# A change to a kernel

A Trainium2 kernel in Tile for eight cores. Each change is traced through the code before it is run; then its result is given, and at the end why.

## The inputs

From the reference program:

~~~python
kernel_name = 'mk_seq_preln_d1_jaxref_r4_ac9fea'
~~~

The reference program's inputs, by name, type and shape, before any split over the cores:

~~~text
L0_attn_hidden: bfloat16 [4, 1024, 256]
L0_attn_Wq: bfloat16 [256, 256]
L0_attn_Wk: bfloat16 [256, 256]
L0_attn_Wv: bfloat16 [256, 256]
L0_attn_Wo: bfloat16 [256, 256]
L0_ffn_gate_w: bfloat16 [8, 256]
L0_ffn_lb_bias: bfloat16 [8]
L0_ffn_expert_gate_w: bfloat16 [8, 128, 256]
L0_ffn_expert_up_w: bfloat16 [8, 128, 256]
L0_ffn_expert_down_w: bfloat16 [8, 256, 128]
L0_ffn_shared_gate_w: bfloat16 [256, 256]
L0_ffn_shared_up_w: bfloat16 [256, 256]
L0_ffn_shared_down_w: bfloat16 [256, 256]
~~~

## The kernel

This version passes the check below.

~~~python
import numpy as np
import concourse.bass as bass
import concourse.tile as tile
from concourse import mybir
from concourse.libnrt import (
    PhysicalAddress,
    get_dma_mask_from_physical,
    logical_to_physical_core_id,
)
BF = mybir.dt.bfloat16
F32 = mybir.dt.float32
F16 = mybir.dt.float16
F32R = mybir.dt.float32r
ACT = mybir.ActivationFunctionType
ALU = mybir.AluOpType
AX = mybir.AxisListType
GROUPS = [list(range(8))]
EPS = 1e-5
BIG = 1.0e30
SHIFT = 9.0
def input_shard_spec():
    r8 = ("core_a", "core_b", "hbm")
    return {
        "L0_ffn_expert_gate_w": (r8, None, None),
        "L0_ffn_expert_up_w": (r8, None, None),
        "L0_ffn_expert_down_w": (r8, None, None),
        "L0_ffn_shared_gate_w": (r8, None),
        "L0_ffn_shared_up_w": (r8, None),
        "L0_ffn_shared_down_w": (r8, None),
    }
def _consts():
    p = np.arange(128)[:, None]
    q = np.arange(64)[None, :]
    own = (p >= 64) & (p - 64 <= q)
    win = own | ((p < 64) & (p > q))
    par = ((np.arange(128) // 16) % 2)[:, None]
    full = np.concatenate([np.eye(128), np.ones((128, 128)), 1.0 - par, par], 1)
    bias = lambda ok: np.where(ok, -4.0 * SHIFT, -BIG)
    first = np.stack([np.concatenate([bias(own), bias(win)], 1), np.concatenate([bias(win)] * 2, 1)])
    addend = np.concatenate([np.eye(128), bias(win), bias(win)], 1)
    n = np.arange(128) + 1
    cap = np.full((2, 128, 4), 2.0 ** 14)
    cap[0, :, 0] = np.where(n == 1, 2.0 ** 23, np.where(n < 4, 2.0 ** 17, np.where(n < 64, 2.0 ** 15, 2.0 ** 14)))
    k = np.arange(192)[None, :]
    wide = np.where((k > p) & (k <= p + 64), 0.0, -BIG)
    return full.astype(np.float16), first, addend, (1.0 / cap).reshape(256, 4).astype(np.float32), wide
def kernel(tc, ins, outs):
    import ml_dtypes
    nc = tc.nc
    out = outs[0][:, :, :].flatten_outer_dims()
    x_d = ins["L0_attn_hidden"][:, :, :].flatten_outer_dims()
    full, first, addend, cap, wide = _consts()
    NCON = full.shape[1]
    i_d = nc.inline_tensor(addend.astype(ml_dtypes.bfloat16), name="itab")
    c_d = nc.inline_tensor(full, name="ctab")
    f_d = nc.inline_tensor(first.reshape(256, 128).astype(ml_dtypes.bfloat16), name="ftab")
    h_d = nc.inline_tensor(cap, name="captab")
    w_d = nc.inline_tensor(wide.astype(ml_dtypes.bfloat16), name="widetab")
    from contextlib import ExitStack
    es = ExitStack()
    with es:
        sb = es.enter_context(tc.sbuf_pool(name="sb", bufs=1))
        wk2 = es.enter_context(tc.sbuf_pool(name="wk2", bufs=2))
        main = es.enter_context(ExitStack())
        ps = main.enter_context(tc.psum_pool(name="ps", bufs=1))
        def bank(tag, shape, dt, name):
            return ps.tile(shape, dt, tag=tag, bufs={"s": 4, "n": 2, "tp": 1, "y": 1}[tag], name=name)
        PE, AC, DV = mybir.EngineType.PE, mybir.EngineType.Activation, mybir.EngineType.DVE
        main.enter_context(tc.manual_schedule(engines={PE, AC, DV}))
        sp_pid = nc.sync.partition_id()
        half = nc.sync.snap(sp_pid % 2)
        xt = sb.tile([128, 5, 256], BF, name="xt")
        con = sb.tile([128, NCON], F16, name="con")
        cb = sb.tile([128, 256], BF, name="cb")
        m0 = sb.tile([128, 128], BF, name="m0")
        wraw = sb.tile([128, 4, 2, 256], BF, name="wraw")
        eg = sb.tile([128, 256], BF, name="eg")
        eu = sb.tile([128, 256], BF, name="eu")
        ed = sb.tile([128, 2, 128], BF, name="ed")
        s4 = sb.tile([32, 3, 256], BF, name="s4")
        gw = sb.tile([8, 256], BF, name="gw")
        lb = sb.tile([128, 8], BF, name="lb")
        cap_t = sb.tile([128, 4], F32, name="cap_t")
        zz = sb.tile([128, 512], BF, name="zz")
        nc.vector.memset(zz[:], 0.0)
        nc.gpsimd.memset(xt[0:64, 0, :], 0.0)
        def load_w(eng, i, n):
            eng.dma_start(out=wraw[:, i, :, :], in_=ins[n][:, :].rearrange("(m p) d -> p m d", p=128))
        nc.sync.dma_start(
            out=xt[:, 1:5, :],
            in_=x_d[bass.ds(sp_pid * 512, 512), :].rearrange("(t p) d -> p t d", p=128),
        )
        nc.sync.dma_start(out=xt[64:128, 0, :], in_=x_d[bass.ds(sp_pid // 2 * 1024 + half * 448, 64), :])
        nc.scalar.dma_start(out=cb[:], in_=i_d[:, :])
        load_w(nc.scalar, 1, "L0_attn_Wk")
        load_w(nc.scalar, 0, "L0_attn_Wq")
        nc.gpsimd.dma_start(out=con[:], in_=c_d[:, :])
        load_w(nc.gpsimd, 2, "L0_attn_Wv")
        nc.gpsimd.dma_start(out=eg[:], in_=ins["L0_ffn_expert_gate_w"][0])
        nc.gpsimd.dma_start(out=eu[:], in_=ins["L0_ffn_expert_up_w"][0])
        nc.gpsimd.dma_start(
            out=ed[:], in_=ins["L0_ffn_expert_down_w"][0].rearrange("(m p) i -> p m i", p=128)
        )
        for i, n in enumerate(["L0_ffn_shared_gate_w", "L0_ffn_shared_up_w", "L0_ffn_shared_down_w"]):
            nc.sync.dma_start(out=s4[:, i, :], in_=ins[n][:, :])
        nc.sync.dma_start(out=m0[:], in_=f_d[bass.ds(half * 128, 128), :])
        nc.sync.dma_start(out=gw[:], in_=ins["L0_ffn_gate_w"][:, :])
        load_w(nc.sync, 3, "L0_attn_Wo")
        nc.gpsimd.dma_start(out=lb[:], in_=ins["L0_ffn_lb_bias"][:].partition_broadcast(128))
        nc.sync.dma_start(out=cap_t[:], in_=h_d[bass.ds(half * 128, 128), :])
        idb = cb[:, 0:128]
        idh = con[:, 0:128]
        ones = con[:, 128:256]
        epsT = sb.tile([128, 1], F32, name="epsT")
        nc.vector.memset(epsT[:], EPS)
        nc.scalar.preload_act_table_set("natural_log_exp_and_others")
        eo = sb.tile([128, 2], F32, name="eo")
        VW = sb.tile([128, 8, 16, 17], F16, name="VW")
        def warm(n):
            pz = bank("y", [128, 512], F32, "pz")
            for w in range(n):
                nc.tensor.matmul(pz[:], zz[:, 0:128], zz[:], start=(w == 0), stop=(w == n - 1))
        st1 = sb.tile([128, 5, 6], F32, name="st1")
        mv1 = sb.tile([128, 5, 2], F32, name="mv1")
        ln1 = sb.tile([128, 5], F32, name="ln1")
        rs1 = sb.tile([128, 5], F32, name="rs1")
        nm1 = sb.tile([128, 5], F32, name="nm1")
        xh = sb.tile([128, 5, 256], F16, name="xh")
        xT = sb.tile([128, 2, 512], BF, name="xT")
        wT = sb.tile([128, 4, 2, 256], BF, name="wT")
        pay = sb.tile([128, 960], BF, name="pay")
        allw = sb.tile([128, 8, 960], BF, name="allw")
        def turn_w(i, tag="s"):
            pt = bank(tag, [128, 2, 256], BF, "pt")
            for m in range(2):
                for k in range(2):
                    nc.tensor.transpose(
                        pt[:, k, m * 128:(m + 1) * 128], wraw[:, i, m, k * 128:(k + 1) * 128], idb
                    )
            return pt
        onerow = sb.tile([1, 128], F32, name="onerow")
        nc.vector.memset(onerow[:], 1.0)
        warm(8)
        for s in (1, 2, 3, 4, 0):
            nc.vector.bn_stats(st1[:, s, :], xt[:, s, :])
        for s in (1, 2, 3, 4, 0):
            nc.vector.bn_aggr(mv1[:, s, :], st1[:, s, :])
        for i in (1, 0, 2):
            pt = turn_w(i)
            nc.scalar.copy(wT[:, i, :, :], pt[:])
        px = bank("tp", [128, 2, 512], BF, "px")
        for k in range(2):
            for s in range(4):
                nc.tensor.transpose(px[:, k, s * 128:(s + 1) * 128], xt[:, s + 1, k * 128:(k + 1) * 128], idb)
        nc.vector.tensor_copy(xT[:], px[:])
        warm(2)
        nc.scalar.activation(ln1[:], mv1[:, :, 1], ACT.Ln, bias=epsT[:])
        nc.scalar.activation(rs1[:], ln1[:], ACT.Exp, scale=-0.5)
        nc.vector.scalar_tensor_tensor(nm1[:], mv1[:, :, 0], -1.0, rs1[:], ALU.mult, ALU.mult)
        for s in (1, 2, 0):
            nc.vector.tensor_scalar(
                xh[:, s, :], xt[:, s, :], mv1[:, s, 0:1], rs1[:, s:s + 1], ALU.subtract, ALU.mult
            )
        for s in (3, 4):
            nc.scalar.activation(
                xh[:, s, :], xt[:, s, :], ACT.Identity, bias=nm1[:, s:s + 1], scale=rs1[:, s:s + 1]
            )
        def share_weights():
            pp = bank("tp", [128, 960], BF, "pp")
            for k in range(2):
                nc.tensor.transpose(pp[:, k * 128:(k + 1) * 128], eg[:, k * 128:(k + 1) * 128], idb)
                nc.tensor.transpose(pp[:, 256 + k * 128:256 + (k + 1) * 128], eu[:, k * 128:(k + 1) * 128], idb)
                nc.tensor.transpose(pp[:, 512 + k * 128:512 + (k + 1) * 128], ed[:, k, :], idb)
            for k in range(2):
                for i in range(3):
                    nc.tensor.transpose(
                        pp[:, 768 + i * 64 + k * 32:768 + i * 64 + (k + 1) * 32],
                        s4[:, i, k * 128:(k + 1) * 128],
                        idb[0:32, 0:32],
                    )
            return pp
        def send_weights(pp):
            nc.vector.tensor_copy(pay[:], pp[:])
            with tc.collective(replica_groups=GROUPS, shared_outs=[allw[:]], sems=1) as cc:
                (wsem,) = cc.sems
                inc = cc.remote_dma_broadcast_einops(
                    allw[:], pay[:], remote_sem=wsem, repeat="R p f -> S p R f"
                )
                cc.wait_inc(wsem, inc, acquire=[allw[:]])
            shw = sb.tile([128, 4, 8, 32], BF, name="shw")
            nc.gpsimd.tensor_copy(
                shw[:].rearrange("p i r s -> p r i s"),
                allw[:, :, 768:896].rearrange("p r (i s) -> p r i s", i=4),
            )
            return shw
        pp = share_weights()
        xhT = sb.tile([128, 2, 640], F16, name="xhT")
        pxa = bank("n", [128, 2, 384], F16, "pxa")
        pxb = bank("n", [128, 2, 256], F16, "pxb")
        for s in (1, 2, 0, 3, 4):
            for k in range(2):
                dst = pxa[:, k, s * 128:(s + 1) * 128] if s < 3 else pxb[:, k, (s - 3) * 128:(s - 2) * 128]
                nc.tensor.transpose(dst, xh[:, s, k * 128:(k + 1) * 128], idh)
        pto = turn_w(3)
        nc.vector.tensor_copy(xhT[:, :, 64:384], pxa[:, :, 64:384])
        nc.scalar.copy(xhT[:, :, 384:640], pxb[:])
        nc.vector.tensor_copy(eo[:], con[:, 256:258])
        nc.vector.tensor_copy(wT[:, 3, :, :], pto[:])
        KT = [sb.tile([128, 2, 320], F32R, name="KT%d" % g) for g in range(2)]
        QT = [sb.tile([128, 2, 2, 4, 64], F32R, name="QT%d" % g) for g in range(2)]
        def project_qk(dst, i, lo, n):
            for t in range(2):
                for k in range(2):
                    nc.tensor.matmul(
                        dst[:, t, :], wT[:, i, k, t * 128:(t + 1) * 128], xhT[:, k, lo:lo + n],
                        start=(k == 0), stop=(k == 1),
                    )
        def split_q(eng, g, o, pq):
            src, dst = pq[:].rearrange("p t (b q) -> p t b q", b=4), QT[g][:, :, o, :, :]
            if eng is nc.scalar:
                eng.activation(dst, src, ACT.Copy, scale=eo[:, o:o + 1])
            else:
                eng.tensor_scalar(dst, src, eo[:, o:o + 1], None, ALU.mult)
        pq = bank("s", [128, 2, 256], F32, "pq")
        pkh = bank("y", [128, 2, 64], F32, "pkh")
        pk = bank("s", [128, 2, 256], F32, "pk")
        project_qk(pq, 0, 128, 256)
        project_qk(pkh, 1, 64, 64)
        project_qk(pk, 1, 128, 256)
        split_q(nc.scalar, 0, 0, pq)
        nc.vector.tensor_copy(KT[0][:, :, 0:64], pkh[:])
        split_q(nc.vector, 0, 1, pq)
        shw = send_weights(pp)
        nc.scalar.copy(KT[0][:, :, 64:320], pk[:])
        nc.vector.tensor_copy(KT[1][:, :, 0:64], KT[0][:, :, 256:320])
        def values(c, vec):
            pv = bank("n", [128, 2, 256], F32, "pv")
            for b in range(2):
                w = 2 * c + b
                for k in range(2):
                    nc.tensor.matmul(
                        pv[:, b, :], xhT[:, k, 64 + w * 64:192 + w * 64], wT[:, 2, k, :],
                        start=(k == 0), stop=(k == 1),
                    )
            pv4 = pv[:].rearrange("p b (h d) -> p (b h) d", h=16)
            vw = VW[:, 2 * c:2 * c + 2, :, 0:16].rearrange("p b h d -> p (b h) d")
            if vec:
                nc.vector.tensor_copy(vw, pv4)
            else:
                nc.scalar.copy(vw, pv4)
        gwT = sb.tile([128, 2, 8], BF, name="gwT")
        gwo = sb.tile([128, 2, 8], F16, name="gwo")
        sgw = sb.tile([128, 8], F32, name="sgw")
        def router_weights():
            pg = bank("tp", [128, 2, 8], BF, "pg")
            for k in range(2):
                nc.tensor.transpose(pg[:, k, :], gw[:, k * 128:(k + 1) * 128], idb[0:8, 0:8])
            nc.vector.tensor_copy(gwT[:], pg[:])
        def router_weights_b():
            po = bank("tp", [128, 4, 8], F32, "po")
            for d in range(2):
                for k in range(2):
                    nc.tensor.matmul(
                        po[:, d, :], wraw[:, 3, k, d * 128:(d + 1) * 128], gwT[:, k, :],
                        start=(k == 0), stop=(k == 1),
                    )
            for k in range(2):
                nc.tensor.matmul(po[:, 2, :], ones, gwT[:, k, :], start=(k == 0), stop=(k == 1))
            nc.vector.tensor_copy(gwo[:], po[:, 0:2, :])
            nc.vector.tensor_copy(sgw[:], po[:, 2, :])
        x1 = sb.tile([128, 4, 256], F32, name="x1")
        x2T = sb.tile([128, 2, 512], F16, name="x2T")
        nl = sb.tile([128, 4, 8], F32, name="nl")
        en = sb.tile([128, 4, 8], F32, name="en")
        sc = sb.tile([128, 4, 8], F32, name="sc")
        m8 = sb.tile([128, 4, 8], F32, name="m8")
        rp = sb.tile([128, 4, 8], F32, name="rp")
        den = sb.tile([128, 4, 1], F32, name="den")
        cat = sb.tile([128, 4, 2, 8], F16, name="cat")
        uns = sb.tile([128, 4, 8], BF, name="uns")
        rec = sb.tile([128, 4, 16], F32, name="rec")
        mv2 = sb.tile([128, 4, 2], F32, name="mv2")
        rs2 = sb.tile([128, 4], F32, name="rs2")
        an, aT, xh2, pys = {}, {}, {}, {}
        def scores(c):
            mk = (m0[:] if c == 0 else cb[:, 128:256]).unsqueeze(1).to_broadcast([128, 4, 128])
            S = [bank("s", [128, 2, 2, 2, 64], F32, "pS") for j in range(4)]
            for pS in S:
                nc.tensor.matmul(
                    pS[:].rearrange("p o t b q -> p (o t) (b q)"), idb, mk, start=True, stop=False
                )
            for t in range(2):
                for b in range(2):
                    w = c % 2 * 2 + b
                    for j in range(4):
                        rows = slice(32 * j, 32 * j + 32)
                        nc.tensor.matmul(
                            S[j][:, :, t, b, :], KT[c // 2][rows, t, w * 64:w * 64 + 128],
                            QT[c // 2][rows, t, :, w, :],
                            start=False, stop=(t == 1 and b == 1),
                        )
            return S
        def exps(S, js):
            out = []
            for j in js:
                pm = wk2.tile([128, 2, 2, 2, 64], F16, tag="M%d" % j, bufs=4, name="pm")
                nc.scalar.activation(pm[:], S[j][:], ACT.Exp, scale=0.25)
                out.append(pm)
            return out
        def weigh(c, P):
            nd = bank("n", [128, 16, 17], F32, "nd")
            for j in range(4):
                for t in range(2):
                    for o in range(2):
                        for b in range(2):
                            h = 8 * t + 2 * j + o
                            nc.tensor.matmul(
                                nd[64 * b:64 * b + 64, h, :], P[j][:, o, t, b, :], VW[:, 2 * c + b, h, :],
                                start=True, stop=True, tile_position=(0, 64 * b),
                            )
            nc.vector.reciprocal(rec[:, c, :], nd[:, 0:16, 16])
            an[c] = wk2.tile([128, 16, 16], F16, name="an")
            nc.vector.tensor_tensor(
                an[c][:], nd[:, 0:16, 0:16], rec[:, c, :].unsqueeze(2).to_broadcast([128, 16, 16]), ALU.mult
            )
        def turn_a(c, eng):
            tp = bank("tp", [128, 2, 128], F16, "tpa")
            for k in range(2):
                nc.tensor.transpose(
                    tp[:, k, :], an[c][:].rearrange("p h d -> p (h d)")[:, k * 128:(k + 1) * 128], idh
                )
            aT[c] = wk2.tile([128, 2, 128], F16, name="aT")
            (nc.scalar.copy if eng is nc.scalar else eng.tensor_copy)(aT[c][:], tp[:])
        def project(c):
            py = bank("s" if c else "y", [128, 264], F32, "py")
            y = py[:, 0:256]
            pys[c] = y
            for k in range(2):
                nc.tensor.matmul(
                    y[:, k * 128:(k + 1) * 128], xT[:, k, c * 128:(c + 1) * 128], idb,
                    start=(k == 0), stop=False,
                )
            for t in range(2):
                nc.tensor.matmul(y, aT[c][:, t, :], wT[:, 3, t, :], start=False, stop=(t == 1))
            lg = py[:, 256:264]
            for k in range(2):
                nc.tensor.matmul(
                    lg, xT[:, k, c * 128:(c + 1) * 128], gwT[:, k, :], start=(k == 0), stop=False
                )
            for t in range(2):
                nc.tensor.matmul(lg, aT[c][:, t, :], gwo[:, t, :], start=False, stop=(t == 1))
            st2 = wk2.tile([128, 6], F32, name="st2")
            nc.vector.bn_stats(st2[:], y)
            nc.vector.bn_aggr(mv2[:, c, :], st2[:])
            nc.vector.scalar_tensor_tensor(nl[:, c, :], sgw[:], mv2[:, c, 0:1], lg, ALU.mult, ALU.subtract)
        def norm_a(c):
            ln2 = wk2.tile([128, 1], F32, name="ln2")
            nc.scalar.activation(ln2[:], mv2[:, c, 1:2], ACT.Ln, bias=epsT[:])
            nc.scalar.activation(rs2[:, c:c + 1], ln2[:], ACT.Exp, scale=-0.5)
        def norm_b(c):
            xh2[c] = wk2.tile([128, 256], F16, name="xh2")
            nc.vector.tensor_scalar(
                xh2[c][:], pys[c], mv2[:, c, 0:1], rs2[:, c:c + 1], ALU.subtract, ALU.mult
            )
            nc.vector.scalar_tensor_tensor(nl[:, c, :], nl[:, c, :], rs2[:, c:c + 1], lb[:], ALU.mult, ALU.subtract)
        def keep(c):
            nc.scalar.copy(x1[:, c, :], pys[c])
        def route():
            nc.vector.tensor_scalar_add(en[:], en[:], 1.0)
            nc.vector.reciprocal(sc[:], en[:])
            for c in range(4):
                nc.vector.max(m8[:, c, :], sc[:, c, :])
            nc.vector.scalar_tensor_tensor(den[:], m8[:, :, 0:1], 1e-8, m8[:, :, 1:2], ALU.add, ALU.add)
            nc.vector.memset(m8[:, :, 2:8], -1.0)
            for c in range(4):
                nc.vector.match_replace(rp[:, c, :], m8[:, c, :], sc[:, c, :], -2.0)
            nc.vector.reciprocal(den[:], den[:])
            nc.vector.tensor_scalar(uns[:], rp[:], -2.0, -BIG, ALU.not_equal, ALU.mult)
            nc.vector.tensor_scalar(cat[:, :, 1, :], rp[:], -2.0, None, ALU.is_equal)
            nc.vector.tensor_tensor(sc[:], sc[:], den[:].to_broadcast([128, 4, 8]), ALU.mult)
            nc.vector.tensor_tensor(cat[:, :, 0, :], sc[:], cat[:, :, 1, :], ALU.mult)
        def turn_x2(c, vec=False):
            px2 = bank("y", [128, 2, 128], F16, "px2")
            for k in range(2):
                nc.tensor.transpose(px2[:, k, :], xh2[c][:, k * 128:(k + 1) * 128], idh)
            if vec:
                nc.vector.tensor_copy(x2T[:, :, c * 128:(c + 1) * 128], px2[:])
            else:
                nc.scalar.copy(x2T[:, :, c * 128:(c + 1) * 128], px2[:])
        hT = sb.tile([128, 10, 512], BF, name="hT")
        def ffn_banks(i):
            return bank("s", [128, 512], F32, "pgt"), bank("nny"[i % 3], [128, 512], F32, "put")
        def gate_up(i, pgt, put, lo=0, hi=512, parts="gu", src=None):
            masked = i >= 2 and src is None
            src = x2T if src is None else src
            for k in range(2) if "g" in parts else ():
                wg = shw[:, k, 4 * i:4 * i + 4, :] if i < 2 else allw[:, i - 2, k * 128:(k + 1) * 128]
                nc.tensor.matmul(
                    pgt[:, lo:hi], wg, src[:, k, lo:hi], start=(k == 0), stop=(k == 1 and not masked)
                )
            for k in range(2) if "u" in parts else ():
                wu = (
                    shw[:, 2 + k, 4 * i:4 * i + 4, :] if i < 2
                    else allw[:, i - 2, 256 + k * 128:256 + (k + 1) * 128]
                )
                nc.tensor.matmul(put[:, lo:hi], wu, src[:, k, lo:hi], start=(k == 0), stop=(k == 1))
        def silu(i, pgt):
            if i >= 2:
                for c in range(4):
                    nc.tensor.matmul(
                        pgt[:, c * 128:(c + 1) * 128], uns[:, c, i - 2:i - 1].to_broadcast([128, 128]), idb,
                        start=False, stop=(c == 3),
                    )
            sg = wk2.tile([128, 512], BF, name="sg")
            nc.scalar.activation(sg[:], pgt[:], ACT.Silu)
            return sg
        def times_up(i, put, sg):
            if i < 2:
                nc.vector.tensor_tensor(hT[:, i, :], put[:], sg[:], ALU.mult)
            else:
                nc.vector.scalar_tensor_tensor(
                    hT[:, i, :], sg[:], wm[:, i - 2:i - 1], put[:], ALU.mult, ALU.mult
                )
        wm = sb.tile([128, 8], F32, name="wm")
        def stats():
            pst = bank("tp", [1, 17], F32, "pst")
            for c in range(4):
                nc.tensor.matmul(pst[:, 0:16], ones[:, 0:1], cat[:, c, :, :], start=(c == 0), stop=(c == 3))
            nc.tensor.matmul(pst[:, 16:17], ones[:, 0:1], safe[:], start=True, stop=True)
            mys = sb.tile([1, 17], F32, name="mys")
            alls = sb.tile([1, 8, 17], F32, name="alls")
            nc.vector.tensor_copy(mys[:], pst[:])
            with tc.collective(replica_groups=GROUPS, shared_outs=[alls[:]], sems=1) as cc:
                (ssem,) = cc.sems
                inc = cc.remote_dma_broadcast_einops(
                    alls[:], mys[:], remote_sem=ssem, repeat="R p f -> S p R f"
                )
                cc.wait_inc(ssem, inc, acquire=[alls[:]])
            return alls
        def mean_weights(alls):
            tot = sb.tile([1, 17], F32, name="tot")
            nc.vector.tensor_reduce(tot[:], alls[:].rearrange("p r f -> p f r"), AX.X, ALU.add)
            cnt = sb.tile([1, 8], F32, name="cnt")
            nc.vector.tensor_scalar_max(cnt[:], tot[:, 8:16], 1.0)
            nc.vector.reciprocal(cnt[:], cnt[:])
            nc.vector.tensor_tensor(cnt[:], tot[:, 0:8], cnt[:], ALU.mult)
            pw = bank("tp", [128, 8], F32, "pw")
            nc.tensor.matmul(pw[:], onerow[:], cnt[:], start=True, stop=True)
            nc.vector.tensor_copy(wm[:], pw[:])
            nc.vector.tensor_scalar(flag[:], tot[:, 16:17], 65536.0, None, ALU.not_equal)
        flag = sb.tile([1, 1], mybir.dt.int32, name="flag")
        safe = sb.tile([128, 1], F16, name="safe")
        def check_rows():
            low = sb.tile([128, 4, 16], F32, name="low")
            fit = sb.tile([128, 4, 16], F32, name="fit")
            nc.gpsimd.tensor_scalar(low[:], rec[:], 2.0 ** -23, None, ALU.is_ge)
            nc.gpsimd.tensor_tensor(fit[:], rec[:], cap_t[:].unsqueeze(2).to_broadcast([128, 4, 16]), ALU.mult)
            nc.gpsimd.tensor_scalar(fit[:], fit[:], 1.0, None, ALU.is_le)
            nc.gpsimd.tensor_tensor(fit[:], fit[:], low[:], ALU.mult)
            nc.gpsimd.tensor_tensor(low[:, 0:2, :], fit[:, 0:2, :], fit[:, 2:4, :], ALU.add)
            w = 16
            nc.gpsimd.tensor_tensor(fit[:, 0, :], low[:, 0, :], low[:, 1, :], ALU.add)
            while w > 2:
                w //= 2
                nc.gpsimd.tensor_tensor(fit[:, 0, 0:w], fit[:, 0, 0:w], fit[:, 0, w:2 * w], ALU.add)
            nc.gpsimd.tensor_tensor(safe[:], fit[:, 0, 0:1], fit[:, 0, 1:2], ALU.add)
        P = {}
        S = scores(0)
        P[0] = exps(S, range(4))
        S = scores(1)
        pq = bank("y", [128, 2, 256], F32, "pq")
        pk = bank("n", [128, 2, 256], F32, "pk")
        project_qk(pq, 0, 384, 256)
        project_qk(pk, 1, 384, 256)
        P[1] = exps(S, (0, 1))
        nc.scalar.copy(KT[1][:, :, 64:320], pk[:])
        P[1] += exps(S, (2, 3))
        nc.vector.tensor_copy(VW[:, :, :, 16], ones)
        split_q(nc.vector, 1, 0, pq)
        split_q(nc.vector, 1, 1, pq)
        values(0, True)
        S = scores(2)
        weigh(0, P[0])
        P[2] = exps(S, range(4))
        values(1, False)
        S = scores(3)
        P[3] = exps(S, range(4))
        turn_a(0, nc.vector)
        weigh(1, P[1])
        router_weights()
        values(2, False)
        router_weights_b()
        project(0)
        turn_a(1, nc.scalar)
        norm_a(0)
        weigh(2, P[2])
        norm_b(0)
        keep(0)
        values(3, False)
        project(1)
        turn_a(2, nc.scalar)
        norm_a(1)
        weigh(3, P[3])
        check_rows()
        keep(1)
        project(2)
        turn_a(3, nc.scalar)
        norm_a(2)
        norm_b(1)
        turn_x2(0)
        g0 = ffn_banks(0)
        g1 = ffn_banks(1)
        gate_up(0, *g0, 0, 128)
        project(3)
        norm_a(3)
        turn_x2(1)
        gate_up(1, *g1, 0, 128)
        gate_up(0, *g0, 128, 256)
        norm_b(2)
        norm_b(3)
        turn_x2(2)
        gate_up(1, *g1, 128, 256)
        gate_up(0, *g0, 256, 384)
        gate_up(1, *g1, 256, 384)
        turn_x2(3, True)
        nc.scalar.activation(en[:], nl[:], ACT.Exp)
        keep(2)
        keep(3)
        route()
        gate_up(0, *g0, 384, 512)
        gate_up(1, *g1, 384, 512)
        g = ffn_banks(2)
        gate_up(2, *g, parts="g")
        times_up(0, g0[1], silu(0, g0[0]))
        times_up(1, g1[1], silu(1, g1[0]))
        alls = stats()
        gate_up(2, *g, parts="u")
        g = {2: g, 3: ffn_banks(3)}
        gate_up(3, *g[3])
        for i in range(2, 10):
            if i == 6:
                unsafe = nc.values_load(flag[0:1, 0:1], min_val=0, max_val=1)
            sg = silu(i, g[i][0])
            if i < 8:
                g[i + 2] = ffn_banks(i + 2)
                gate_up(i + 2, *g[i + 2])
            if i == 2:
                mean_weights(alls)
            times_up(i, g[i][1], sg)
        ob = sb.tile([128, 4, 256], BF, name="ob")
        go = sb.tile([128, 8, 4, 256], BF, name="go")
        pd = [bank("s", [128, 256], F32, "pd") for c in range(4)]
        def down(c, i):
            rhs = allw[:, :, 896 + i * 32:896 + (i + 1) * 32] if i < 2 else allw[:, i - 2, 512:768]
            nc.tensor.matmul(
                pd[c][:], hT[:, i, c * 128:(c + 1) * 128], rhs, start=(i == 0), stop=(i == 9)
            )
        for c in (0, 1):
            for i in range(9):
                down(c, i)
        for c in range(4):
            for i in range(9 if c < 2 else 0, 10):
                down(c, i)
            nc.vector.tensor_tensor(ob[:, c, :], pd[c][:], x1[:, c, :], ALU.add)
        o4 = out.rearrange("(r c p) d -> p r c d", p=128, c=4)
        with tc.collective(replica_groups=GROUPS, shared_outs=[go[:]], sems=4) as cc:
            for arm in tc.SwitchCoreId([mybir.EngineType.Pool, mybir.EngineType.SP, mybir.EngineType.Activation], n=256):
                rank = arm.logical % 8
                root = logical_to_physical_core_id(arm.logical - rank, arm.node_id_4)
                pa = PhysicalAddress.from_phys(root, node_id=arm.node_id_4)
                if rank == 0:
                    cc.wait_entry_barrier(synchronizes=[go[:]])
                    for c in range(4):
                        total = 0
                        for r in range(1, 8):
                            src = logical_to_physical_core_id(arm.logical + r, arm.node_id_4)
                            total += bin(get_dma_mask_from_physical(src, root)).count("1")
                        cc.wait_inc(cc.sems[c], total, acquire=[go[:, :, c, :]], block_collective=False)
                        nc.scalar.dma_start(out=o4[:, 0, c, :], in_=ob[:, c, :])
                        nc.sync.dma_start(out=o4[:, 1:8, c, :], in_=go[:, 1:8, c, :])
                else:
                    for c in range(4):
                        cc.remote_dma(
                            go[:, rank, c, :], ob[:, c, :], remote_sem=cc.sems[c],
                            pid=pa.pnc, routing_id=pa.rid,
                            dma_engine_mask=get_dma_mask_from_physical(arm.pa.phys, root),
                        )
        main.close()
        with tc.If(unsafe != 0), tc.sbuf_pool(name="fs", bufs=1) as fs, tc.sbuf_pool(
            name="fw", bufs=1
        ) as fw, tc.psum_pool(name="fp", bufs=2) as fp:
            ew = nc.vector
            w32 = fs.tile([128, 4, 2, 256], F32, name="w32")
            ew.tensor_copy(w32[:], wT[:])
            id32 = fs.tile([128, 128], F32, name="id32")
            ew.tensor_copy(id32[:], idb)
            gw32 = fs.tile([128, 2, 8], F32, name="gw32")
            ew.tensor_copy(gw32[:], gwT[:])
            lb32 = fs.tile([128, 8], F32, name="lb32")
            ew.tensor_copy(lb32[:], lb[:])
            one32 = fs.tile([128, 1], F32, name="one32")
            ew.memset(one32[:], 1.0)
            win = fs.tile([128, 192], BF, name="win")
            nc.sync.dma_start(out=win[:], in_=w_d[:, :])
            wmask = fs.tile([128, 192], F32, name="wmask")
            ew.tensor_copy(wmask[:], win[:])
            xkT = fs.tile([128, 2, 192], F32, name="xkT")
            ew.memset(xkT[:], 0.0)
            x1all = fs.tile([128, 32, 256], F32, name="x1all")
            x2all = fs.tile([128, 32, 256], F16, name="x2all")
            selall = fs.tile([128, 32, 8], F32, name="selall")
            ftot = fs.tile([1, 16], F32, name="ftot")
            ew.memset(ftot[:], 0.0)
            def fbank(shape, dt, tag):
                return fp.tile(shape, dt, tag=tag, name="f" + tag)
            def layernorm(dst, src):
                st = fw.tile([128, 6], F32, name="fst")
                mv = fw.tile([128, 2], F32, name="fmv")
                rs = fw.tile([128, 1], F32, name="frs")
                ew.bn_stats(st[:], src)
                ew.bn_aggr(mv[:], st[:])
                nc.scalar.activation(rs[:], mv[:, 1:2], ACT.Ln, bias=epsT[:])
                nc.scalar.activation(rs[:], rs[:], ACT.Exp, scale=-0.5)
                ew.tensor_scalar(dst, src, mv[:, 0:1], rs[:], ALU.subtract, ALU.mult)
            def turn(dst, src):
                pt = fbank([128, 2, 128], F32, "a")
                for k in range(2):
                    nc.tensor.transpose(pt[:, k, :], src[:, k * 128:(k + 1) * 128], id32[:])
                ew.tensor_copy(dst, pt[:])
            def attend(i):
                fx = fw.tile([128, 256], BF, name="fx")
                nc.sync.dma_start(out=fx[:], in_=x_d[bass.ds(i * 128, 128), :])
                fh = fw.tile([128, 256], F32, name="fh")
                layernorm(fh[:], fx[:])
                turn(xkT[:, :, 64:192], fh[:])
                fq = fw.tile([128, 2, 2, 128], F32, name="fq")
                fk = fw.tile([128, 2, 192], F32, name="fk")
                for t in range(2):
                    pq = fbank([128, 128], F32, "b")
                    pk = fbank([128, 192], F32, "c")
                    for k in range(2):
                        nc.tensor.matmul(
                            pq[:], w32[:, 0, k, t * 128:(t + 1) * 128], xkT[:, k, 64:192],
                            start=(k == 0), stop=(k == 1),
                        )
                    for k in range(2):
                        nc.tensor.matmul(
                            pk[:], w32[:, 1, k, t * 128:(t + 1) * 128], xkT[:, k, :],
                            start=(k == 0), stop=(k == 1),
                        )
                    for o in range(2):
                        ew.tensor_scalar(fq[:, t, o, :], pq[:], eo[:, o:o + 1], None, ALU.mult)
                    ew.tensor_copy(fk[:, t, :], pk[:])
                fva = fw.tile([128, 256], F32, name="fva")
                fvb = fw.tile([64, 256], F32, name="fvb")
                for dst, lo, n in ((fva, 0, 128), (fvb, 128, 64)):
                    pv = fbank([n, 256], F32, "b")
                    for k in range(2):
                        nc.tensor.matmul(
                            pv[:], xkT[:, k, lo:lo + n], w32[:, 2, k, :], start=(k == 0), stop=(k == 1)
                        )
                    ew.tensor_copy(dst[:], pv[:])
                fa = fw.tile([128, 256], F32, name="fa")
                for h in range(16):
                    t, j, o = h // 8, h % 8 // 2, h % 2
                    rows = slice(32 * j, 32 * j + 32)
                    pS = fbank([128, 192], F32, "c")
                    nc.tensor.matmul(pS[:], fq[rows, t, o, :], fk[rows, t, :], start=True, stop=True)
                    sm = fw.tile([128, 192], F32, name="fsm")
                    mx = fw.tile([128, 1], F32, name="fmx")
                    dn = fw.tile([128, 1], F32, name="fdn")
                    ew.scalar_tensor_tensor(sm[:], pS[:], 0.25, wmask[:], ALU.mult, ALU.add)
                    ew.tensor_reduce(mx[:], sm[:], AX.X, ALU.max)
                    ew.tensor_scalar(sm[:], sm[:], mx[:], None, ALU.subtract)
                    nc.scalar.activation(sm[:], sm[:], ACT.Exp)
                    ew.tensor_reduce(dn[:], sm[:], AX.X, ALU.add)
                    ew.reciprocal(dn[:], dn[:])
                    pt = fbank([128, 2, 128], F32, "a")
                    nc.tensor.transpose(pt[:, 0, :], sm[:, 0:128], id32[:])
                    nc.tensor.transpose(pt[0:64, 1, :], sm[:, 128:192], id32[:])
                    pT = fw.tile([128, 2, 128], F32, name="fpT")
                    ew.tensor_copy(pT[:, 0, :], pt[:, 0, :])
                    ew.tensor_copy(pT[0:64, 1, :], pt[0:64, 1, :])
                    po = fbank([128, 16], F32, "b")
                    nc.tensor.matmul(po[:], pT[:, 0, :], fva[:, h * 16:h * 16 + 16], start=True, stop=False)
                    nc.tensor.matmul(po[:], pT[0:64, 1, :], fvb[:, h * 16:h * 16 + 16], start=False, stop=True)
                    ew.tensor_scalar(fa[:, h * 16:h * 16 + 16], po[:], dn[:], None, ALU.mult)
                ew.tensor_copy(xkT[:, :, 0:64], xkT[:, :, 128:192])
                ew.tensor_copy(wmask[:, 0:64], win[:, 0:64])
                faT = fw.tile([128, 2, 128], F32, name="faT")
                turn(faT[:], fa[:])
                py = fbank([128, 256], F32, "c")
                for t in range(2):
                    nc.tensor.matmul(py[:], faT[:, t, :], w32[:, 3, t, :], start=(t == 0), stop=(t == 1))
                f1 = fw.tile([128, 256], F32, name="f1")
                ew.tensor_tensor(f1[:], py[:], fx[:], ALU.add)
                ew.tensor_copy(x1all[:, bass.ds(i, 1), :].rearrange("p o d -> p (o d)"), f1[:])
                f2 = fw.tile([128, 256], F32, name="f2")
                layernorm(f2[:], f1[:])
                f2T = fw.tile([128, 2, 128], F32, name="f2T")
                turn(f2T[:], f2[:])
                ew.tensor_copy(
                    x2all[:, bass.ds(i, 1), :].rearrange("p o d -> p (o d)"), f2T[:].rearrange("p k t -> p (k t)")
                )
                pl = fbank([128, 8], F32, "b")
                for k in range(2):
                    nc.tensor.matmul(pl[:], f2T[:, k, :], gw32[:, k, :], start=(k == 0), stop=(k == 1))
                fl = fw.tile([128, 8], F32, name="fl")
                f8 = fw.tile([128, 8], F32, name="f8")
                fr = fw.tile([128, 8], F32, name="fr")
                fd = fw.tile([128, 1], F32, name="fd")
                fc = fw.tile([128, 2, 8], F32, name="fc")
                ew.tensor_tensor(fl[:], pl[:], lb32[:], ALU.add)
                nc.scalar.activation(fl[:], fl[:], ACT.Exp, scale=-1.0)
                ew.tensor_scalar_add(fl[:], fl[:], 1.0)
                ew.reciprocal(fl[:], fl[:])
                ew.max(f8[:], fl[:])
                ew.scalar_tensor_tensor(fd[:], f8[:, 0:1], 1e-8, f8[:, 1:2], ALU.add, ALU.add)
                ew.memset(f8[:, 2:8], -1.0)
                ew.match_replace(fr[:], f8[:], fl[:], -2.0)
                ew.reciprocal(fd[:], fd[:])
                ew.tensor_scalar(fc[:, 1, :], fr[:], -2.0, None, ALU.is_equal)
                ew.scalar_tensor_tensor(fc[:, 0, :], fl[:], fd[:], fc[:, 1, :], ALU.mult, ALU.mult)
                ew.tensor_copy(selall[:, bass.ds(i, 1), :].rearrange("p o d -> p (o d)"), fc[:, 1, :])
                pt = fbank([1, 16], F32, "c")
                nc.tensor.matmul(pt[:], one32[:], fc[:].rearrange("p a e -> p (a e)"), start=True, stop=True)
                ew.tensor_tensor(ftot[:], ftot[:], pt[:], ALU.add)
            with tc.For_i(0, 4, 1) as b:
                ew.memset(wmask[:, 0:64], -BIG)
                with tc.For_i(0, 8, 1) as t:
                    attend(b * 8 + t)
            fcnt = fs.tile([1, 8], F32, name="fcnt")
            fwm = fs.tile([128, 8], F32, name="fwm")
            ew.tensor_scalar_max(fcnt[:], ftot[:, 8:16], 1.0)
            ew.reciprocal(fcnt[:], fcnt[:])
            ew.tensor_tensor(fcnt[:], ftot[:, 0:8], fcnt[:], ALU.mult)
            pw = fbank([128, 8], F32, "b")
            nc.tensor.matmul(pw[:], onerow[:], fcnt[:], start=True, stop=True)
            ew.tensor_copy(fwm[:], pw[:])
            with tc.For_i(0, 32, 1) as i:
                xT2 = fw.tile([128, 2, 128], F16, name="xT2")
                ew.tensor_copy(
                    xT2[:].rearrange("p k t -> p (k t)"), x2all[:, bass.ds(i, 1), :].rearrange("p o d -> p (o d)")
                )
                cf = fw.tile([128, 8], F32, name="cf")
                ew.tensor_tensor(cf[:], selall[:, bass.ds(i, 1), :].rearrange("p o d -> p (o d)"), fwm[:], ALU.mult)
                acc = fw.tile([128, 256], F32, name="acc")
                ew.tensor_copy(acc[:], x1all[:, bass.ds(i, 1), :].rearrange("p o d -> p (o d)"))
                for e in range(10):
                    pg = fbank([128, 128], F32, "a")
                    pu = fbank([128, 128], F32, "b")
                    gate_up(e, pg, pu, 0, 128, src=xT2)
                    sg = fw.tile([128, 128], F32, name="fsg")
                    nc.scalar.activation(sg[:], pg[:], ACT.Silu)
                    fhT = fw.tile([128, 128], BF, name="fhT")
                    ew.tensor_tensor(fhT[:], pu[:], sg[:], ALU.mult)
                    pd_ = fbank([128, 256], F32, "c")
                    rhs = allw[:, :, 896 + e * 32:896 + (e + 1) * 32] if e < 2 else allw[:, e - 2, 512:768]
                    nc.tensor.matmul(pd_[:], fhT[:], rhs, start=True, stop=True)
                    if e < 2:
                        ew.tensor_tensor(acc[:], pd_[:], acc[:], ALU.add)
                    else:
                        ew.scalar_tensor_tensor(acc[:], pd_[:], cf[:, e - 2:e - 1], acc[:], ALU.mult, ALU.add)
                fo = fw.tile([128, 256], BF, name="fo")
                ew.tensor_copy(fo[:], acc[:])
                nc.sync.dma_start(out=out[bass.ds(i * 128, 128), :], in_=fo[:])
~~~

## The check

Each version is built for the chip and then run in the instruction-level simulator with its race detector on. The run must end, and the outputs must be finite and agree with the reference within bounds. A version can fail by a data race, a semaphore race, a deadlock, NaN or inf, wrong values, a read of memory that it has not written, or a refusal by the build. The simulator fills memory that was never written with NaN and refuses most reads of bytes that still belong to an earlier tile. Tile gives a tile its slot at its first write; tiles of one tag take their slots in the order in which the code first writes them, while other ready work may be reordered; a deadlock over slots is found when the kernel is built.

## Change 1, to the kernel above

~~~diff
--- before.py
+++ after.py
@@ -282,10 +282,12 @@
         mv2 = sb.tile([128, 4, 2], F32, name="mv2")
         rs2 = sb.tile([128, 4], F32, name="rs2")
         an, aT, xh2, pys = {}, {}, {}, {}
-        def scores(c):
+        def scores(c, between=None):
             mk = (m0[:] if c == 0 else cb[:, 128:256]).unsqueeze(1).to_broadcast([128, 4, 128])
             S = [bank("s", [128, 2, 2, 2, 64], F32, "pS") for j in range(4)]
-            for pS in S:
+            for n, pS in enumerate(S):
+                if n == 2 and between:
+                    between()
                 nc.tensor.matmul(
                     pS[:].rearrange("p o t b q -> p (o t) (b q)"), idb, mk, start=True, stop=False
                 )
@@ -358,10 +360,15 @@
             nc.scalar.activation(ln2[:], mv2[:, c, 1:2], ACT.Ln, bias=epsT[:])
             nc.scalar.activation(rs2[:, c:c + 1], ln2[:], ACT.Exp, scale=-0.5)
         def norm_b(c):
-            xh2[c] = wk2.tile([128, 256], F16, name="xh2")
-            nc.vector.tensor_scalar(
-                xh2[c][:], pys[c], mv2[:, c, 0:1], rs2[:, c:c + 1], ALU.subtract, ALU.mult
-            )
+            xh2[c] = wk2.tile([128, 256], F16, name="xh2", bufs=4)
+            if c < 2:
+                nm2 = wk2.tile([128, 1], F32, name="nm2")
+                nc.gpsimd.tensor_scalar(nm2[:], mv2[:, c, 0:1], rs2[:, c:c + 1], -1.0, ALU.mult, ALU.mult)
+                nc.scalar.activation(xh2[c][:], pys[c], ACT.Identity, bias=nm2[:], scale=rs2[:, c:c + 1])
+            else:
+                nc.vector.tensor_scalar(
+                    xh2[c][:], pys[c], mv2[:, c, 0:1], rs2[:, c:c + 1], ALU.subtract, ALU.mult
+                )
             nc.vector.scalar_tensor_tensor(nl[:, c, :], nl[:, c, :], rs2[:, c:c + 1], lb[:], ALU.mult, ALU.subtract)
         def keep(c):
             nc.scalar.copy(x1[:, c, :], pys[c])
@@ -380,7 +387,7 @@
             nc.vector.tensor_tensor(sc[:], sc[:], den[:].to_broadcast([128, 4, 8]), ALU.mult)
             nc.vector.tensor_tensor(cat[:, :, 0, :], sc[:], cat[:, :, 1, :], ALU.mult)
         def turn_x2(c, vec=False):
-            px2 = bank("y", [128, 2, 128], F16, "px2")
+            px2 = bank("tp" if c == 2 else "y", [128, 2, 128], F16, "px2")
             for k in range(2):
                 nc.tensor.transpose(px2[:, k, :], xh2[c][:, k * 128:(k + 1) * 128], idh)
             if vec:
@@ -467,59 +474,55 @@
         P = {}
         S = scores(0)
         P[0] = exps(S, range(4))
-        S = scores(1)
         pq = bank("y", [128, 2, 256], F32, "pq")
         pk = bank("n", [128, 2, 256], F32, "pk")
         project_qk(pq, 0, 384, 256)
         project_qk(pk, 1, 384, 256)
-        P[1] = exps(S, (0, 1))
-        nc.scalar.copy(KT[1][:, :, 64:320], pk[:])
-        P[1] += exps(S, (2, 3))
         nc.vector.tensor_copy(VW[:, :, :, 16], ones)
         split_q(nc.vector, 1, 0, pq)
+        S = scores(1, lambda: values(0, True))
         split_q(nc.vector, 1, 1, pq)
-        values(0, True)
+        nc.scalar.copy(KT[1][:, :, 64:320], pk[:])
+        P[1] = exps(S, range(4))
+        weigh(0, P[0])
+        values(1, False)
         S = scores(2)
-        weigh(0, P[0])
         P[2] = exps(S, range(4))
-        values(1, False)
-        S = scores(3)
-        P[3] = exps(S, range(4))
         turn_a(0, nc.vector)
         weigh(1, P[1])
         router_weights()
         values(2, False)
         router_weights_b()
+        S = scores(3)
+        P[3] = exps(S, range(4))
+        turn_a(1, nc.vector)
         project(0)
-        turn_a(1, nc.scalar)
         norm_a(0)
         weigh(2, P[2])
-        norm_b(0)
-        keep(0)
         values(3, False)
         project(1)
+        norm_b(0)
         turn_a(2, nc.scalar)
         norm_a(1)
         weigh(3, P[3])
         check_rows()
-        keep(1)
+        turn_x2(0)
         project(2)
+        norm_b(1)
         turn_a(3, nc.scalar)
         norm_a(2)
-        norm_b(1)
-        turn_x2(0)
+        turn_x2(1)
+        project(3)
+        norm_b(2)
+        norm_a(3)
         g0 = ffn_banks(0)
         g1 = ffn_banks(1)
-        gate_up(0, *g0, 0, 128)
-        project(3)
-        norm_a(3)
-        turn_x2(1)
-        gate_up(1, *g1, 0, 128)
-        gate_up(0, *g0, 128, 256)
-        norm_b(2)
+        gate_up(0, *g0, 0, 256)
+        keep(0)
+        keep(1)
+        turn_x2(2)
         norm_b(3)
-        turn_x2(2)
-        gate_up(1, *g1, 128, 256)
+        gate_up(1, *g1, 0, 256)
         gate_up(0, *g0, 256, 384)
         gate_up(1, *g1, 256, 384)
         turn_x2(3, True)
~~~

### Trace

1. The diff, hunk by hunk.
 - `scores(c, between=None)`: a callback runs before the third mask matmul. Tag "s" (4 banks), plus whatever the callback touches.
 - `norm_b`: `xh2` gets `bufs=4`. For c < 2, a GpSimd `nm2` and a ScalarE Identity replace the VectorE op reading `pys[c]`.
 - `turn_x2`: tag "tp" for c == 2, "y" otherwise. Both tags have one bank.
 - Main sequence: `values`, `weigh`, `turn_a` and `scores` are interleaved differently. `turn_a(1)` moves to VectorE. `keep(0)` and `keep(1)` move below `turn_x2(0)`, `turn_x2(1)` and `gate_up(0, *g0, 0, 256)`. `gate_up` slices become 0..256.

2. Callback hunk. Does `values(0, True)`, sitting between mask matmuls, find a bank and all its inputs? The "n" order is now `pxa`, `pxb`, `pk`, `pv0`, `nd0`, `pv1`, `nd1`. With two banks, `pk` follows `pxa` and `pv0` follows `pxb`. Both older tiles were read earlier by `nc.vector.tensor_copy(xhT[:, :, 64:384], ...)` and `nc.scalar.copy(xhT[:, :, 384:640], pxb[:])`, so `pv0` has a bank. `wT[:, 2]` and `xhT` are also written earlier. Accumulation groups of `S[0]` and `S[1]` are open meanwhile, but `pv0` lies in another bank, so its `start` cannot clear their bits.

3. `scores(1)` needs four "s" banks, and these are freed by `P[0] = exps(S, range(4))`, earlier on ScalarE. It reads `KT[1 // 2]`, which is `KT[0]`, at columns 128..319 for w = 2 and 3. These were filled by `nc.scalar.copy(KT[0][:, :, 64:320], pk[:])`. `QT[0]` was filled by the two early `split_q` calls. No missing data here.

4. `weigh(0, P[0])` now runs before `scores(2)`. `nd0` must wait for `pk`, whose reader `nc.scalar.copy(KT[1][:, :, 64:320], pk[:])` stands after `exps` of chunk 0 and before those of chunk 1. That copy waits only on the projections, which precede on TensorE. `VW` column 16 and the values of chunk 0 are written on VectorE before. `scores(2)` reads `KT[1]` and `QT[1]`, and all their writers are above it. The chain moves forward.

5. `turn_a(0)`, `router_weights`, `router_weights_b` and `turn_a(1, nc.vector)` share the single "tp" bank. Each tile has its reader on VectorE directly after its writer: `aT[0]`, `gwT`, `gwo`/`sgw`, `aT[1]`. The next tile's writer comes after that reader in code, so no cycle appears. `an` and `aT` have two slots each: `an[2]` follows the transposes of `an[0]`, and `aT[2]` follows `project(0)`, which reads `aT[0]`. Four `P` tiles per tag fit `bufs=4`.

6. `scores(3)` after `values(2, False)`: its four "s" banks are freed by `P[2] = exps(...)`, above on ScalarE. `project(1)` to `project(3)` then take "s" banks after `exps(3)`, which ScalarE reaches before the `norm_a(0)` work. This clears the way for three `py` tiles in "s".

7. `norm_b` operands. `nm2` on GpSimd reads `mv2` and `rs2`, both in SBUF, so the PSUM ban on that engine in the Trainium skill's PSUM page is not touched. `pys[c]` is read by ScalarE, which may read PSUM, and a per-partition bias and scale are what its ACTIVATE takes. -mean times rs as bias gives the same normalised value. `nm2` has two slots for two uses, and four `xh2` slots cover four chunks. Legal.

8. Tag "y" and `turn_x2(0)`. In `project`, `py = bank("s" if c else "y", ...)` is unchanged, so for c = 0 the tile sits in "y", and `bank` gives "y" one buffer. The previous "y" tile, `pq`, is freed by `split_q(nc.vector, 1, 1, pq)`, so `project(0)` starts. Who reads `pys[0]`? VectorE `bn_stats` in `project(0)`, ScalarE Identity in `norm_b(0)`, and `nc.scalar.copy(x1[:, c, :], pys[c])` in `keep(0)`; the `nl` op in `project(0)` reads `lg`, other columns of the same `py` tile. The bank is therefore free only after `keep(0)`.

9. Does anything first write another "y" tile before `keep(0)`? After `norm_b(0)`, the new order is `turn_a(2, nc.scalar)`, `norm_a(1)`, `weigh(3, P[3])`, `check_rows()`, `turn_x2(0)`. With c = 0, `bank("tp" if c == 2 else "y", ...)` gives "y". Its first write is a TensorE transpose and must wait for `py0` to be released, so it waits for `keep(0)`. The old order called `keep(0)` straight after `norm_b(0)`, ahead of `turn_x2(0)`; that order has gone.

10. Can `keep(0)` run anyway? `tc.manual_schedule(engines={PE, AC, DV})` names TensorE, ScalarE and VectorE, so as its name reads those three keep written order. `turn_x2(0)` has `vec=False`, so it ends with `nc.scalar.copy(x2T[:, :, c * 128:(c + 1) * 128], px2[:])` on ScalarE. That copy waits for the transposes, and the transposes wait for `keep(0)`. `keep(0)` is also on ScalarE, behind `turn_a(3, nc.scalar)`, `norm_a(2)`, `turn_x2(1)` and more. The Trainium skill's PSUM page describes the ScalarE queue as strict FIFO, so a blocked head stops what follows. TensorE is also stopped: `project(2)` stands behind the blocked transposes. The cycle is: transposes of `px2(0)` → release of `py0` → `keep(0)` → ScalarE copy of `px2(0)` → those transposes.

11. Does the "s" side show the same fault? `py1`, `py2`, `py3` and the gate bank of `g0` fill four banks. The gate bank of `g1` would be fifth and needs `py1`, released by `keep(1)`. Its first write is `gate_up(1, *g1, 0, 256)`, after `keep(1)` in code, while the matmuls of `gate_up(0, *g0, 0, 256)` wait only on `x2T` of chunks 0 and 1. So "s" holds; the move accounts for "s" but not for `py0` in "y".

12. Remaining places. `turn_x2(2)` in "tp" follows the tile of `turn_a(3)`, copied earlier by ScalarE. `norm_b(3)` on VectorE precedes `turn_x2(3, True)`. All four `nl` rows are final before `nc.scalar.activation(en[:], nl[:], ACT.Exp)`. No second fault appears.

13. Weighing. The cycle of steps 8 to 10 follows from tile tags and written order, on every timing of the data, and comes before any output is produced. The body of `manual_schedule` is not printed, so a freedom for ScalarE to take `keep(0)` early cannot be ruled out entirely. The forecast is a deadlock over the single "y" slot, most likely found when the kernel is built.

Verdict before the run: it deadlocks (chance of passing: 4 in 100).

### Result

The version deadlocked.

~~~text
concourse.bass_interp.DeadlockException: Deadlock detected!
Tile px2_689 (needed by I-690, InstMatmult from kernel.py::392) is waiting for a slot of tag 'y' of pool 'ps' (bufs=1); all of that tag's slots are held by py_557.
If the tiles on a line above must be live at the same time, raise bufs= for their tag or give some of them another tag.
Core 0, ins I-691, InstMatmult from kernel.py::392 deadlocked waiting for instruction I-690, InstMatmult from kernel.py::392 to start in instruction I-691
Core 0, ins I-692, InstTensorCopy from kernel.py::396 deadlocked waiting for instruction I-691, InstMatmult from kernel.py::392 to complete in instruction I-692
Core 0, ins I-692, InstTensorCopy from kernel.py::396 deadlocked waiting for instruction I-690, InstMatmult from kernel.py::392 to complete in instruction I-692
Core 0, ins I-694, InstMatmult from kernel.py::341 deadlocked waiting for instruction I-691, InstMatmult from kernel.py::392 to start in instruction I-694
Core 0, ins I-695, InstMatmult from kernel.py::341 deadlocked waiting for instruction I-694, InstMatmult from kernel.py::341 to start in instruction I-695
Core 0, ins I-696, InstMatmult from kernel.py::346 deadlocked waiting for instruction I-695, InstMatmult from kernel.py::341 to start in instruction I-696
Core 0, ins I-696, InstMatmult from kernel.py::346 deadlocked waiting for instruction I-694, InstMatmult from kernel.py::341 to start in instruction I-696
Core 0, ins I-697, InstMatmult from kernel.py::346 deadlocked waiting for instruction I-696, InstMatmult from kernel.py::346 to start in instruction I-697
Core 0, ins I-697, InstMatmult from kernel.py::346 deadlocked waiting for instruction I-695, InstMatmult from concourse/kernel
~~~

## Trying a fix

Step 10 found this cycle. The message's py_557 is the `py` of `project(0)`, sole holder of tag 'y'; px2_689 is chunk 0's `px2`, with I-690 and I-691 its transposes and I-692 its ScalarE copy. A repair must put `keep(0)` ahead of `turn_x2(0)`.

~~~diff
--- before.py
+++ after.py
@@ -507,4 +507,5 @@
         weigh(3, P[3])
         check_rows()
+        keep(0)
         turn_x2(0)
         project(2)
@@ -519,5 +520,4 @@
         g1 = ffn_banks(1)
         gate_up(0, *g0, 0, 256)
-        keep(0)
         keep(1)
         turn_x2(2)
~~~

`keep(0)` now waits only on `project(0)` and stands on ScalarE before the copy of `px2`, so the bank of `py` is released and the transposes can start. No tile or byte is added. In "s", `keep(1)` still precedes the first write of the gate bank of `g1`, and chunk 2 uses "tp" after `turn_a(3)`. The remaining risk is a fault hidden so far, such as the GpSimd `nm2` operation or its rounding; both look legal and small. Chance of passing: 90 in 100.

The patched version passed the check.

The pass confirms that the one "y" bank is freed in time, and the GpSimd `nm2` and its rounding stay within the check; the patched version was not run on a chip. The patch cures the fault by restoring the order that `px2` needs. It gives up the late place of `keep(0)`, whose copy again stands on ScalarE ahead of that of `px2`. `keep(1)` keeps its new place. No hunk was tested alone. The sentence that a repair must put `keep(0)` ahead of `turn_x2(0)` is too strong: by the code, moving the `px2` tiles of chunks 0 and 1 out of "y", for instance to "tp", would also break this cycle, and the message itself names another tag as a remedy. That was not run.

## Why change 1 failed

Tile releases a slot only after every access to its tile, and under `manual_schedule` TensorE, ScalarE and VectorE keep written order. The last reader of a tile in a one-buffer tag must therefore stand, on its engine, ahead of whatever waits for the next tile of that tag. Before the change `keep(0)` followed `norm_b(0)` directly, above `turn_x2(0)`, which protected these lines.

On a chip. The build stops while the instructions are being ordered, so no program exists and nothing reaches a chip.

The trace in hindsight. Steps 8 to 10 decided it, and they hold: one "y" bank, `py` of chunk 0 held until `keep(0)`, and ScalarE blocked on the copy ahead of it. Step 11 is wrong that the matmuls of `gate_up(0, *g0, 0, 256)` wait only on `x2T`: they also read `shw` and write an up bank of tag "n", and neither needs anything from `keep(0)` or `keep(1)`. Its result, that "s" holds, agrees with the patched version, which keeps three `py` tiles there and passes. Step 4's "must wait for `pk`" is stronger than the code shows, since the bank of `pv0` would serve `nd0` too. Step 13 left open whether `manual_schedule`, whose body is not printed, might let `keep(0)` run early; the deadlock settles that it did not.

To carry over. When a last reader is moved later under a manual schedule, count the tag's live tiles against its buffers. Where a later tile needs the slot that this reader frees, check that nothing ahead of the reader on its engine waits for that later tile, whether directly or through the written order of another engine. With one buffer, every next tile of the tag needs this check.
